# A change to a kernel

A Trainium2 kernel in raw Bass. Each change is traced through the code before it is run; then its result is given, and at the end why.

## The inputs

The reference program's inputs, by name, type and shape:

~~~text
x: float32 [4, 512, 512]
ctx_1024: float32 [4, 512, 256]
L0_xattn_in_proj_w: float32 [512, 256]
L0_xattn_conv_w: float32 [512, 4]
L0_xattn_conv_b: float32 [512]
L0_xattn_x_proj_w: float32 [48, 512]
L0_xattn_dt_proj_w: float32 [512, 16]
L0_xattn_dt_proj_b: float32 [512]
L0_xattn_A_log: float32 [512, 16]
L0_xattn_D: float32 [512]
L0_ffn_wa: float32 [512, 16]
L0_ffn_rg: float32 [16, 512, 256]
L0_ffn_rgb: float32 [16, 256]
L0_ffn_rw1: float32 [16, 512, 256]
L0_ffn_rb1: float32 [16, 256]
L0_ffn_rw2: float32 [16, 256, 512]
L0_ffn_rb2: float32 [16, 512]
L0_ffn_sg: float32 [2, 512, 256]
L0_ffn_sgb: float32 [2, 256]
L0_ffn_sw1: float32 [2, 512, 256]
L0_ffn_sb1: float32 [2, 256]
L0_ffn_sw2: float32 [2, 256, 512]
L0_ffn_sb2: float32 [2, 512]
~~~

## The kernel

This version passes the check below. Parts that the changes do not touch are left out, as marked.

~~~python
from contextlib import ExitStack
import concourse.bass as bass
from concourse import mybir
F32 = mybir.dt.float32
F32R = mybir.dt.float32r
I32 = mybir.dt.int32
U32 = mybir.dt.uint32
ALU = mybir.AluOpType
ACT = mybir.ActivationFunctionType
AX_X = mybir.AxisListType.X
P = 128
BANK = 512
B, L, D = 4, 512, 512
DM, DI, DS, DR, DC = 256, 512, 16, 16, 4
E, SH, F, TOPK = 16, 2, 256, 2
T = B * L
NT = T // P
LT = L // P
EC = DI // P
KC = D // P
MC = DM // P
FC = F // P
STEPS = B * DS
NBLK = (T * TOPK + E * (P - 1)) // P
SLOTS = 3
RING = 4
XD = DR + 2 * DS
EPS = 1e-5
def kernel_body(nc, x, ctx_t, in_proj_t, conv_w, conv_b, x_proj_t, dt_proj_t, dt_b,
                               a_log, d_skip, wa, r_up, r_b1, r_down, r_b2, s_up, s_bg, s_b1,
                               s_down, s_b2, out):
    xn_dram = nc.dram_tensor("xn_scratch", [T + P, D], F32, kind="Internal").ap()
    pair_dram = nc.dram_tensor("pair_of_slot", [NBLK * P, 2], F32, kind="Internal").ap()
    with ExitStack() as ctx:
        def sb(name, shape, dt=F32):
            return ctx.enter_context(nc.sbuf_tensor(name, shape, dt))
        def sem(name):
            return ctx.enter_context(nc.semaphore(name))
        ps = ctx.enter_context(nc.psum_tensor("ps", [P, 8, BANK], F32))
        r0 = sb("r0", [P, 10240])
        with ExitStack() as first:
# ... lines 42 to 48 stand in the diff
            n = 1
            for s in shape:
                n *= s
            v = region[:, start:start + n]
            if len(shape) == 2:
                v = v.rearrange("p (a b) -> p a b", b=shape[1])
            if len(shape) == 3:
                v = v.rearrange("p (a b c) -> p a b c", b=shape[1], c=shape[2])
            return v
        ctx_sb = view(rt, 0, MC, T)
        inp_sb = view(rt, MC * T, MC, DI)
        u = view(ru, 0, B, EC * L).rearrange("p b (e l) -> p b e l", l=L)
        delta = view(rd, 0, EC, T)
        du_t = view(rt, 0, NT, DI)
        x_dbl = view(rt, 3 * T, B, L)
        d_u = view(r0, 4096, 2, EC, L)
        no_rows = view(rd, 7680, D)
        conv = view(r0, 8192, 4, L)
        e_abs = view(r0, 0, 2, EC, L)
        one_e = view(r0, 4096, 2, EC, L)
        PROJ_BANK = DT_BANK = (0, 1, 4, 5)
        TURN_BANK = (6, 7, 2, 3)
# ... lines 71 to 80 left out
        gate = view(r0, 4096, EC, L)
        SIDE_BANK = (4, 5, 6, 7)
        x_head, x_rest = (tuple(view(split_d, (2 * i + part) * KC * L, KC, L) for i in range(2)) for part in range(2))
        sup_raw = view(ru, SH * KC * 2 * F, SH, KC * 2 * F).rearrange("p s (k f) -> p s k f", k=KC)
        sup_head, sup_rest = (view(split_u, part * SH * KC * 2 * F, SH, KC * 2 * F).rearrange("p s (k f) -> p s k f", k=KC)
                              for part in range(2))
        sdown_raw = view(rt, SH * FC * D, SH, FC * D).rearrange("p s (c d) -> p s c d", c=FC)
        sdown_head, sdown_rest = (view(split_t, part * SH * FC * D, SH, FC * D).rearrange("p s (c d) -> p s c d", c=FC)
                                  for part in range(2))
        sy_raw = view(rt, 2 * SH * FC * D + SH * FC * L, SH * FC, L)
        sy_head, sy_rest = (view(split_t, 2 * SH * FC * D + part * SH * FC * L, SH * FC, L) for part in range(2))
        def one_pass(ap):
            return ap.bitcast(F32R)
        UP = KC * 2 * F
        up_w = view(r0, 0, SLOTS, UP)
        b1_w = view(r0, SLOTS * UP, SLOTS, 2 * F)
        xg = view(r0, 10240 - RING * D, RING, D)
        B2_AT = EC * T - E // 2 * D
        UPS_AT = B2_AT + E * D
        LATE_AT = UPS_AT + 2 * 2 * UP
# ... lines 101 to 113 stand in the diff
        xproj_sb = sb("xproj_sb", [P, EC, XD])
        dtproj_sb = sb("dtproj_sb", [DR, DI])
        convw_sb = sb("convw_sb", [P, EC, DC])
        convb_sb = sb("convb_sb", [P, EC])
# ... lines 118 to 122 left out
        wa_raw = sb("wa_raw", [P, KC, E])
        wa_rest = sb("wa_rest", [P, KC, E])
        wa_head = sb("wa_head", [P, KC, E])
        sbg_sb = sb("sbg_sb", [P, SH, FC])
        sb1_sb = sb("sb1_sb", [P, SH, FC])
        sb2_sb = sb("sb2_sb", [P, SH, D])
# ... lines 129 to 144 left out
        wsum = sb("wsum", [P, NT])
        pair = sb("pair", [P, TOPK, NT, 2])
        pad_i = sb("pad_i", [NBLK, P], I32)
        iota_i = sb("iota_i", [P, 48], I32)
# ... lines 149 to 154 stand in the diff
        nblk = sb("nblk", [P, E])
        blk_end = sb("blk_end", [P, E])
        slot_base = sb("slot_base", [P, E])
        place = sb("place", [P, NT, E])
# ... lines 159 to 167 left out
        blk_f = sb("blk_f", [P, NBLK])
        blk_e = sb("blk_e", [P, NBLK], I32)
        blk_new = sb("blk_new", [P, NBLK])
        blk_run = sb("blk_run", [P, NBLK])
        blk_load = sb("blk_load", [P, NBLK], I32)
        blk_slot = sb("blk_slot", [P, NBLK], I32)
# ... lines 174 to 179 left out
        consts_zeroed consts_made dskip_made nega_made
# ... lines 181 to 183 left out
        decay_zeroed decay_ready bcol_ready dbut_ready dbut_made_a dbu_ready state_ready st_ready mac_done prod_made prod_added side_added
        x_even x_odd ln1_stat ln1_aggr ln1_var ln1_rstd ln1_ready gate_ready gt_ready gated x1_ready
        ln2_stat ln2_aggr ln2_var ln2_rstd xn_ready xnt_ready xnt_copied base_xn base_ready logits_ready
        xn_even_stored xn_odd_stored b2s_made
# ... lines 188 to 198 stand in the diff
            return tensor[:, bass.ds(t, 1)].rearrange("p o n -> p (o n)")
        def since(eng, semaphore, count):
            if not (isinstance(count, int) and count <= 0):
                eng.wait_ge(semaphore, count)
# ... lines 203 to 210 stand in the diff
        def _(sp):
            s = S
            sp.dma_start(inp_sb, in_proj_t).then_inc(s["loaded_first"], 16)
            sp.dma_start(convw_sb[:], conv_w).then_inc(s["loaded_first"], 16)
# ... lines 215 to 225 left out
            sp.dma_start(sb2_sb[:], s_b2.unsqueeze(0).to_broadcast([P, SH, D])).then_inc(s["loaded_shared"], 16)
# ... lines 227 to 233 left out
            for b in range(B):
                if b + 2 < B:
                    sp.wait_ge(s["x1_ready"], (b + 1) * LT)
                    sp.wait_ge(s["gate_ready"], (b + 1) * EC)
                    sp.dma_start(xb[b % 2], x[b + 2]).then_inc(s["x_odd" if b % 2 else "x_even"], 16)
                for lt in range(LT):
# ... lines 240 to 246 stand in the diff
            sp.wait_ge(s["xn_odd_stored"], 16 * NT // 2)
            def load(weights, r_weights, loaded, j, r):
                e = sp.value_load(blk_e[0:1, ds(j, 1)], min_val=0, max_val=E - 1)
                new = sp.value_load(blk_load[0:1, ds(j, 1)], min_val=0, max_val=1)
                slot_j = sp.value_load(blk_slot[0:1, ds(j, 1)], min_val=0, max_val=SLOTS - 1)
                sp.dma_start(weights[:, ds(slot_j, 1)], r_weights[ds(e, 1)].rearrange("e p n -> p e n"), cond=new).then_inc(s[f"{loaded}_{r}"], 16)
                if loaded == "down":
                    sp.dma_start(b1_w[:, ds(slot_j, 1)], r_b1[ds(e, 1)].unsqueeze(0).to_broadcast([P, 1, 2 * F]),
# ... lines 255 to 266 stand in the diff
                load_up(j, j)
            sp.wait_ge(s["sh_ready"], SH * FC * (B - 1))
            sp.dma_start(b2_all[:, E // 2:E], r_b2[E // 2:E].unsqueeze(0).to_broadcast([P, E // 2, D])).then_inc(s["loaded_b2"], 16)
            sp.wait_ge(s["ids_stored"], 16 * TOPK * NT)
            sp.dma_start(pair_r[:].rearrange("j p o -> j (p o)"),
                         pair_dram.rearrange("(j p) o -> j (p o)", p=P)).then_inc(s["ids_loaded"], 16)
            sp.wait_ge(s["sh_ready"], SH * FC * B)
            for j in range(SLOTS):
                load_down(j, j)
            sp.wait_ge(s["base_stored"], 16 * NT)
            sp.dma_start(b2_all[:, 0:E // 2], r_b2[0:E // 2].unsqueeze(0).to_broadcast([P, E // 2, D])).then_inc(s["loaded_b2"], 16)
            for j in range(1, RING):
                if j >= SLOTS:
                    load_down(j, j)
                load_up(j + 2, (j + 2) % RING)
            with sp.Fori(1, (NBLK - 2) // RING) as jj:
                for r in range(RING):
                    load_down(RING * jj + r, r)
                    load_up(RING * jj + r + 2, (r + 2) % RING)
# ... lines 286 to 290 left out
        def _(pool):
# ... lines 292 to 296 left out
            pool.iota(pad_i[:], [[1, P]], base=T, channel_multiplier=0).then_inc(s["consts_zeroed"], 1)
            pool.memset(minus_half[:], -0.5).then_inc(s["consts_zeroed"], 1)
            pool.wait_ge(s["consts_zeroed"], 6)
            pool.affine_select(out=ident[:], in_=ident[:], compare_op=ALU.not_equal, fill=1.0, base=0,
                               pattern=[[-1, P]], channel_multiplier=1).then_inc(s["consts_made"], 1)
            pool.affine_select(out=one_pass(before[:]), in_=ones[:], compare_op=ALU.is_gt, fill=0.0, base=0,
# ... lines 303 to 316 stand in the diff
                since(pool, s["dsk_ready"], LT * (b - 1))
                for ec in range(EC):
                    pool.tensor_scalar(d_u[:, b % 2, ec], u[:, b, ec], dskip_sb[:, ec:ec + 1], 1.0,
                                       ALU.mult, ALU.mult).then_inc(s["dskip_made"], 1)
            def less_lost(b):
# ... lines 322 to 324 left out
                pool.tensor_tensor(d, d, e_abs[:, b % 2], ALU.subtract).then_inc(s["relu_less"], 1)
            def delta_u(b):
# ... lines 327 to 329 left out
                pool.tensor_tensor(u[:, b], delta[:, :, b * L:(b + 1) * L], u[:, b], ALU.mult).then_inc(s["du_made"], 1)
# ... lines 331 to 344 left out
            def columns(b, step_pair):
                q = b * BPAIRS + step_pair
                since(pool, s["dbut_ready"], LAST * 2 * q)
                pool.tensor_copy(bcol[:], bc[:, b * LT:b * LT + LAST, ds(2 * step_pair + DR, 2)]).then_inc(s["bcol_ready"], 1)
            def turned_products(b, n, half, step_pair):
# ... lines 350 to 354 left out
                for lt in range(LAST):
                    pool.tensor_scalar(dbu_t[:, half, lt], du_t[:, b * LT + lt], bcol[:, lt, half:half + 1],
                                       1.0, ALU.mult, ALU.mult).then_inc(s["dbut_ready"], 1)
            def add_even(b, step_pair):
# ... lines 359 to 361 left out
                pool.tensor_tensor(acc[:, b * LT + LAST], acc[:, b * LT + LAST], prod[0], ALU.add).then_inc(s["prod_added"], 1)
# ... lines 363 to 419 left out
            def base(b):
                for lt in range(LT):
                    t = b * LT + lt
                    pool.wait_ge(s["xn_ready"], t + 1)
                    pool.tensor_tensor(acc[:, t], acc[:, t], xn[b % 2][:, lt], ALU.add).then_inc(s["base_xn"], 1)
                    pool.wait_ge(s["base_xn"], t + 1)
                    pool.tensor_tensor(acc[:, t], acc[:, t], sb2_sb[:, 0], ALU.add).then_inc(s["base_ready"], 1)
            def rest(to, value, head, made):
                pool.tensor_tensor(one_pass(to), value, head, ALU.subtract).then_inc(s[made], 1)
# ... lines 429 to 446 left out
            base(3)
            pool.wait_ge(s["slots_ready"], 1)
            pool.wait_ge(s["pair_made"], 1)
            pool.wait_ge(s["weights_ready"], TOPK)
            pool.wait_ge(s["id_zero"], 16)
            for k in range(TOPK):
                for t in range(NT):
                    pool.indirect_dma_start(out=pair_dram, out_offset=bass.IndirectOffsetOnAxis(slot[:, k, t:t + 1], 0),
                                            in_=pair[:, k, t, :], in_offset=None).then_inc(s["ids_stored"], 16)
            def store_base(t):
                pool.wait_ge(s["so_added"], t + 1)
                pool.dma_start(out[t * P:(t + 1) * P, :], acc[:, t]).then_inc(s["base_stored"], 16)
            for t in range(NT - LT):
                store_base(t)
            pool.wait_ge(s["ids_ready"], 1)
            pool.wait_ge(s["xn_even_stored"], 16 * NT // 2)
            pool.wait_ge(s["xn_odd_stored"], 16 * NT // 2)
            pool.wait_ge(s["pad_stored"], 16 * 2)
            def fetch(j):
# ... lines 466 to 487 stand in the diff
                j = i - BEHIND
# ... lines 489 to 496 stand in the diff
            pool.wait_ge(s["y_even"], 16 * ((NBLK + 1) // 2))
            pool.wait_ge(s["y_odd"], 16 * (NBLK // 2))
        @block.scalar
        def _(act):
# ... lines 501 to 516 left out
            def copy_x_dbl(b):
                act.wait_ge(s["xd_ready"], b + 1)
                act.copy(x_dbl[0:XD, b], ps[0:XD, 2]).then_inc(s["xd_copied"], 1)
# ... lines 520 to 523 left out
            def copy_d_u(t):
                act.wait_ge(s["dsk_ready"], t + 1)
                act.copy(acc[:, t], ps[:, 6 + t % 2]).then_inc(s["dsk_copied"], 1)
# ... lines 527 to 664 left out
            act.copy(one_pass(sup_head[:, 0]), sup_raw[:, 0]).then_inc(s["suph_made"], 1)
            act.copy(one_pass(sup_head[:, 1]), sup_raw[:, 1]).then_inc(s["suph_made"], 1)
# ... lines 667 to 669 left out
            act.copy(one_pass(sdown_head), sdown_raw).then_inc(s["sdh_made"], 1)
# ... lines 671 to 707 left out
                if i > 10:
                    hidden_heads(i - 1)
            hidden_heads(15)
# ... lines 711 to 736 stand in the diff
                    wait_apart(act, s["y_odd" if half else "y_even"], 16 * pair)
# ... lines 738 to 759 stand in the diff
            with act.Fori(1, (NBLK - 2) // RING) as jj:
                for r in range(RING):
                    step(RING * jj + r, jj, r)
            for j in range((NBLK - 2) // RING * RING, NBLK):
                step(j, j // RING, j % RING)
# ... lines 765 to 767 left out
        def _(dve):
            s = S
            for i in range(NT):
                dve.wait_ge(s["conv_first"], i + 1)
                c, ec = conv[:, i % 4], i % EC
                for back in range(1, DC):
                    if back > 1:
                        dve.wait_ge(s["conv_tap"], (DC - 2) * i + back - 1)
                    dve.scalar_tensor_tensor(
                        out=c[:, back:L], in0=ps[:, PROJ_BANK[i % 4], 0:L - back],
                        scalar=convw_sb[:, ec, DC - 1 - back:DC - back], in1=c[:, back:L],
                        op0=ALU.mult, op1=ALU.add).then_inc(s["conv_done" if back == DC - 1 else "conv_tap"], 1)
            def one_and_lost(b):
# ... lines 781 to 786 left out
                dve.tensor_scalar(one_b, e_b, 1.0, None, ALU.add).then_inc(s["onep_made"], 1)
                dve.wait_ge(s["onep_made"], b + 1)
                dve.scalar_tensor_tensor(out=e_b, in0=one_b, scalar=-1.0, in1=e_b, op0=ALU.add,
                                         op1=ALU.subtract).then_inc(s["lost_made"], 1)
            def relu(b):
                for ec in range(EC):
                    dve.wait_ge(s["abs_made"], b * EC + ec + 1)
                    dve.tensor_scalar(delta[:, ec, b * L:(b + 1) * L], ps[:, DT_BANK[ec]], dtb_sb[:, ec:ec + 1], 0.0,
                                      ALU.add, ALU.max).then_inc(s["relu_made"], 1)
            def add_logarithm(b):
# ... lines 797 to 799 left out
                dve.tensor_tensor(d, one_e[:, b % 2], d, ALU.add).then_inc(s["delta_ready"], 1)
            def delta_u(b):
# ... lines 802 to 804 left out
                dve.tensor_tensor(u[:, b], delta[:, :, b * L:(b + 1) * L], u[:, b], ALU.mult).then_inc(s["du_last"], 1)
# ... lines 806 to 877 left out
            def gate_and_add(b, tiles):
                for lt in tiles:
# ... lines 880 to 885 left out
                    dve.tensor_tensor(acc[:, t], ps[:, SIDE_BANK[lt]], acc[:, t], ALU.mult).then_inc(s["gated"], 1)
                    dve.wait_ge(s["gated"], t + 1)
                    dve.tensor_tensor(acc[:, t], acc[:, t], xb[b % 2][:, lt], ALU.add).then_inc(s["x1_ready"], 1)
# ... lines 889 to 892 left out
            def normed(b):
                dve.wait_ge(s["ln2_aggr"], LT * (b + 1))
                dve.tensor_scalar(var_eps2[:], meanvar2[:, :, 1], EPS, None, ALU.add).then_inc(s["ln2_var"], 1)
# ... lines 896 to 900 left out
                for lt in range(LT):
                    dve.tensor_scalar(xn[b % 2][:, lt], acc[:, b * LT + lt], meanvar2[:, lt, 0:1], rstd2[:, lt:lt + 1],
                                      ALU.subtract, ALU.mult).then_inc(s["xn_ready"], 1)
            def token_rests(b):
                for lt in range(LT):
                    t = b * LT + lt
                    dve.wait_ge(s["xnt_copied"], t + 1)
                    cols = slice(lt * P, (lt + 1) * P)
                    dve.tensor_tensor(one_pass(x_rest[b % 2][:, :, cols]), ps[:, SIDE_BANK[lt]].rearrange("p (k n) -> p k n", n=P),
                                      x_head[b % 2][:, :, cols], ALU.subtract).then_inc(s["xr_made"], 1)
            def hidden_rests(i):
                q = i % (SH * FC)
                dve.wait_ge(s["syh_made"], i + 1)
                dve.tensor_tensor(one_pass(sy_rest[:, q]), sy_raw[:, q], sy_head[:, q], ALU.subtract).then_inc(s["syr_made"], 1)
            def hidden_shared(i):
                q = i % (SH * FC)
                dve.wait_ge(s["sg_ready"], i + 1)
                since(dve, s["so_ready"], LT * (i // (SH * FC)))
                dve.scalar_tensor_tensor(out=sy_raw[:, q], in0=ps[:, 2 * (i % 2) + 1],
                                         scalar=sb1_sb[:, q // FC, q % FC:q % FC + 1], in1=sg[:, i % 2],
                                         op0=ALU.add, op1=ALU.mult).then_inc(s["sy_ready"], 1)
            def add_shared(b, tiles):
                for lt in tiles:
                    t = b * LT + lt
                    dve.wait_ge(s["so_ready"], t + 1)
# ... lines 926 to 932 stand in the diff
                dve.wait_ge(s["top_made"], NT)
                for t in range(NT):
                    dve.max_index(topi[:, t], top[:, t], aff[:, t]).then_inc(s["topi_made"], 1)
# ... lines 936 to 943 left out
                dve.tensor_tensor(one_pass(member[:]), hot[:, 0], hot[:, 1], ALU.add).then_inc(s["member_made"], 1)
            def weigh_pairs():
                dve.tensor_tensor(wsum[:], top[:, :, 0], top[:, :, 1], ALU.add).then_inc(s["wsum_made"], 1)
# ... lines 947 to 949 left out
                dve.tensor_copy(pair[:, :, :, 0], tok_f[:].unsqueeze(1).to_broadcast([P, TOPK, NT])).then_inc(s["pair_made"], 1)
                for k in range(TOPK):
                    dve.tensor_tensor(pair[:, k, :, 1], top[:, :, k], wsum[:], ALU.mult).then_inc(s["weights_ready"], 1)
            def place_pairs():
                dve.wait_ge(s["count_ready"], 1)
                dve.tensor_scalar(cnt_blk[:], ps[:, SIDE_BANK[0], 0:E], 1.0 / P, None, ALU.mult).then_inc(s["cnt_made"], 1)
                dve.wait_ge(s["cnt_made"], 1)
                dve.tensor_tensor(full[:], cnt_blk[:].unsqueeze(2).to_broadcast([P, E, E]),
                                  iota_f[:, 0:E].unsqueeze(1).to_broadcast([P, E, E]), ALU.is_gt).then_inc(s["full_made"], 1)
                dve.wait_ge(s["full_made"], 1)
                dve.tensor_reduce(nblk[:], full[:], AX_X, ALU.add).then_inc(s["nblk_made"], 1)
                dve.wait_ge(s["nblk_made"], 1)
                dve.tensor_tensor_scan(blk_end[:], ones[:, 0:E], nblk[:], 0.0, ALU.mult, ALU.add).then_inc(s["nblk_made"], 1)
                dve.wait_ge(s["nblk_made"], 2)
                dve.tensor_tensor(slot_base[:], blk_end[:], nblk[:], ALU.subtract).then_inc(s["base_made"], 1)
                dve.wait_ge(s["base_made"], 1)
                dve.wait_ge(s["rank_ready"], 1)
                dve.scalar_tensor_tensor(out=place[:], in0=slot_base[:].unsqueeze(1).to_broadcast([P, NT, E]),
                                         scalar=float(P), in1=ps[:, SIDE_BANK[1], 0:NT * E].rearrange("p (t e) -> p t e", e=E),
                                         op0=ALU.mult, op1=ALU.add).then_inc(s["place_made"], 1)
                dve.wait_ge(s["place_made"], 1)
                for k in range(TOPK):
                    dve.tensor_tensor(picked[:, k], hot[:, k], place[:], ALU.mult).then_inc(s["picked_made"], 1)
                dve.wait_ge(s["picked_made"], TOPK)
                dve.tensor_reduce(slot_f[:], picked[:], AX_X, ALU.add).then_inc(s["slotf_made"], 1)
                dve.wait_ge(s["slotf_made"], 1)
                dve.tensor_copy(slot[:], slot_f[:]).then_inc(s["slots_ready"], 1)
            def list_blocks():
                dve.tensor_tensor(blk_cmp[:], blk_end[:].unsqueeze(1).to_broadcast([P, NBLK, E]),
                                  iota_f[:, 0:NBLK].unsqueeze(2).to_broadcast([P, NBLK, E]), ALU.is_le).then_inc(s["blkc_made"], 1)
                dve.wait_ge(s["blkc_made"], 1)
                dve.tensor_reduce(blk_f[:], blk_cmp[:], AX_X, ALU.add).then_inc(s["blkc_made"], 1)
                dve.wait_ge(s["blkc_made"], 2)
                dve.tensor_scalar(blk_e[:], blk_f[:], float(E - 1), None, ALU.min).then_inc(s["blkm_made"], 1)
                dve.wait_ge(s["blkm_made"], 1)
                dve.memset(blk_new[:, 0:1], 1.0).then_inc(s["new_made"], 1)
# ... lines 986 to 991 stand in the diff
                turn = iota_f[:, SLOTS:SLOTS * rounds + 1:SLOTS]
                dve.tensor_tensor(blk_cmp[:, :, 0:rounds], blk_run[:].unsqueeze(2).to_broadcast([P, NBLK, rounds]),
                                  turn.unsqueeze(1).to_broadcast([P, NBLK, rounds]), ALU.is_ge).then_inc(s["run_made"], 1)
                dve.wait_ge(s["run_made"], 2)
                dve.tensor_reduce(blk_f[:], blk_cmp[:, :, 0:rounds], AX_X, ALU.add).then_inc(s["run_made"], 1)
                dve.wait_ge(s["run_made"], 3)
                dve.scalar_tensor_tensor(out=blk_slot[:], in0=blk_f[:], scalar=-float(SLOTS), in1=blk_run[:],
                                         op0=ALU.mult, op1=ALU.add).then_inc(s["blocks_ready"], 1)
# ... lines 1000 to 1049 left out
            add_shared(2, every)
            for i in range(12, 16):
                hidden_shared(i)
                hidden_rests(i)
# ... lines 1054 to 1074 stand in the diff
                dve.wait_ge(s["hg_ready"], j + 1)
                dve.wait_ge(s["hb_ready"], j + 1)
                dve.tensor_tensor(hy[:, half], hg[:, half], hb[:, half, F:2 * F], ALU.mult).then_inc(s["hy_ready"], 1)
            def add_bias(j, half):
                e = dve.value_load(blk_e[0:1, ds(j, 1)], min_val=0, max_val=E - 1)
# ... lines 1080 to 1120 stand in the diff
        def _(pe):
            s = S
            def project_in(b):
                pe.wait_ge(s[f"ctx_{b}"], 16)
                for ec in range(EC):
                    i = b * EC + ec
                    since(pe, s["conv_done"], i - 3)
                    for mc in range(MC):
                        mm = pe.matmul(ps[:, PROJ_BANK[i % 4]], inp_sb[:, mc, ec * P:(ec + 1) * P],
                                       ctx_sb[:, mc, b * L:(b + 1) * L], start=(mc == 0), stop=(mc == MC - 1))
                    mm.then_inc(s["proj_ready"], 1)
            def project_x(b):
                pe.wait_ge(s["u_ready"], EC * (b + 1))
                since(pe, s["xd_copied"], b)
                for ec in range(EC):
                    mm = pe.matmul(ps[0:XD, 2], xproj_sb[:, ec, :], u[:, b, ec],
                                   start=(ec == 0), stop=(ec == EC - 1))
                mm.then_inc(s["xd_ready"], 1)
                for lt in range(LT):
# ... lines 1140 to 1142 left out
                    for ec in range(EC):
                        mm = pe.transpose(ps[:, 6 + t % 2, ec * P:(ec + 1) * P], d_u[:, b % 2, ec, lt * P:(lt + 1) * P], ident[:])
                    mm.then_inc(s["dsk_ready"], 1)
                    if lt == 1:
                        pe.wait_ge(s["xd_copied"], b + 1)
                        since(pe, s["bc_copied"], b)
                        for i in range(LT):
                            mm = pe.transpose(ps[:, 3, i * XD:(i + 1) * XD], x_dbl[0:XD, b, i * P:(i + 1) * P], ident[0:XD, 0:XD])
                        mm.then_inc(s["bc_ready"], 1)
# ... lines 1152 to 1157 left out
            def turn_du(b):
# ... lines 1159 to 1165 left out
                for lt in range(LT):
                    t = b * LT + lt
                    since(pe, s["dut_copied_v" if lt % 2 else "dut_copied_a"], 2 * (b - 1) + lt // 2 + 1)
                    for ec in range(EC):
                        mm = pe.transpose(ps[:, TURN_BANK[lt], ec * P:(ec + 1) * P], u[:, b, ec, lt * P:(lt + 1) * P], ident[:])
# ... lines 1171 to 1190 left out
            def products(k, half):
                pe.wait_ge(s["dbut_ready"], LAST * (k + 1))
                pe.wait_ge(s["dbut_made_a"], k + 1)
                for ec in range(EC):
                    since(pe, s["state_ready"], EC * (k - 1) + ec + 1)
                    for lt in range(LT):
                        mm = pe.transpose(ps[:, ec, lt * P:(lt + 1) * P], dbu_t[:, half, lt, ec * P:(ec + 1) * P], ident[:])
                    mm.then_inc(s["dbu_ready"], 1)
            def states(q, odd):
                k = 2 * q + odd
                pe.wait_ge(s["state_ready"], EC * (k + 1))
                for lt in range(LT):
# ... lines 1203 to 1210 left out
                    for ec in range(EC):
                        mm = pe.transpose(ps[:, 4 + lt, ec * P:(ec + 1) * P], state[:, odd, ec, lt * P:(lt + 1) * P], ident[:])
# ... lines 1213 to 1222 left out
            def turn_gates(b):
# ... lines 1224 to 1228 left out
                for lt in range(LT):
                    for ec in range(EC):
                        mm = pe.transpose(ps[:, SIDE_BANK[lt], ec * P:(ec + 1) * P], gate[:, ec, lt * P:(lt + 1) * P], ident[:])
                    mm.then_inc(s["gt_ready"], 1)
            def turn_normed(b):
# ... lines 1234 to 1237 left out
                for lt in range(LT):
                    pe.wait_ge(s["xn_ready"], b * LT + lt + 1)
                    for kc in range(KC):
                        mm = pe.transpose(ps[:, SIDE_BANK[lt], kc * P:(kc + 1) * P], xn[b % 2][:, lt, kc * P:(kc + 1) * P], ident[:])
                    mm.then_inc(s["xnt_ready"], 1)
            def split_product(to, operands, first=True, last=True):
                n = len(operands)
                for i, (l_head, l_rest, r_head, r_rest) in enumerate(operands):
                    pe.matmul(to, one_pass(l_head), one_pass(r_head), start=(first and i == 0), stop=False)
                    pe.matmul(to, one_pass(l_head), one_pass(r_rest), start=False, stop=False)
                    mm = pe.matmul(to, one_pass(l_rest), one_pass(r_head), start=False,
                                   stop=(last and i == n - 1))
                return mm
# ... lines 1251 to 1265 left out
            def up_shared(i):
                b, q = i // (SH * FC), i % (SH * FC)
                e, fc = q // FC, q % FC
# ... lines 1269 to 1271 left out
                for part in range(2):
                    col = part * F + fc * P
                    mm = split_product(ps[:, 2 * (i % 2) + part],
# ... lines 1275 to 1277 left out
            def down_shared(b, tiles=range(LT)):
# ... lines 1279 to 1283 left out
                for lt in tiles:
# ... lines 1285 to 1287 left out
                    for q in range(SH * FC):
                        pe.wait_ge(s["syr_made"], SH * FC * b + q + 1)
                        mm = split_product(ps[:, 6 + lt % 2],
# ... lines 1291 to 1293 left out
            def count_and_rank():
                pe.wait_ge(s["member_made"], 1)
                for t in range(NT):
                    mm = pe.matmul(ps[:, SIDE_BANK[0], 0:E], one_pass(ones[:]), one_pass(member[:, t]), start=(t == 0), stop=(t == NT - 1))
                mm.then_inc(s["count_ready"], 1)
                pe.matmul(ps[:, SIDE_BANK[1], 0:NT * E], one_pass(before[:]), one_pass(member[:].rearrange("p t e -> p (t e)")), start=True, stop=False)
                for t in range(NT - 1):
                    mm = pe.matmul(ps[:, SIDE_BANK[1], (t + 1) * E:NT * E], one_pass(ones[:]),
# ... lines 1302 to 1345 left out
            pe.wait_ge(s["place_made"], 1)
            pe.wait_ge(s["ids_loaded"], 16)
            for o in range(2):
# ... lines 1349 to 1399 stand in the diff
            with pe.Fori(1, (NBLK - 2) // RING) as jj:
                for r in range(RING):
# ... lines 1402 to 1413 stand in the diff
    import numpy as np
    w = w.reshape(*w.shape[:-2], n, P, w.shape[-1])
    return np.swapaxes(w, -3, -2)
def kernel(**inputs):
# ... lines 1418 to 1421 left out
    laid = {
        "x": i["x"].reshape(B, LT, P, D).transpose(0, 2, 1, 3),
# ... lines 1424 to 1431 left out
        "d_skip": _columns(i["D"], EC),
# ... lines 1433 to 1453 left out
~~~

## The check

Each version is built for the chip and then run in the instruction-level simulator with its race detector on. The run must end, and the outputs must be finite and agree with the reference within bounds. A version can fail by a data race, a semaphore race, a deadlock, NaN or inf, wrong values, a read of memory that it has not written, or a refusal by the build. The simulator fills memory that was never written with NaN and refuses most reads of bytes that still belong to an earlier tile. The race detector takes semaphore waits and drains, with what follows from them, as order. Queue order serves between TensorE's matmuls and transposes, except in the row-tile case below; on another engine it does not order a compute instruction's write after an earlier compute instruction's read, whatever the distance. It also counts as data races, when nothing orders them, two engines on one PSUM bank and 32-partition quadrant, reads included; two matmuls from different row tiles of one tiling mode into one bank and quadrant; and two Pool instructions in which different Q7 cores both read or both write the same 16 partitions, the cores being counted from each operand's start partition. A wait on an engine's compute instruction covers its earlier compute instructions. Most reads of SBUF or PSUM bytes last written under another tensor's name are refused, padding included.

## Change 1, to the kernel above

~~~diff
--- before.py
+++ after.py
@@ -42,7 +42,7 @@
             mem = first.enter_context(nc.sbuf_tensor("mem", [P, 3 * EC * T], F32))
             acc = first.enter_context(nc.sbuf_tensor("acc", [P, NT, DI], F32))
         split = sb("split", [P, 3 * EC * T])
-        split_acc = sb("split_acc", [P, NT * DI])
+        acc_again = sb("acc_again", [P, NT * DI])
         ru, rd, rt = (mem[:, i * EC * T:(i + 1) * EC * T] for i in range(3))
         split_u, split_d, split_t = (split[:, i * EC * T:(i + 1) * EC * T] for i in range(3))
         def view(region, start, *shape):
@@ -101,13 +101,10 @@
         down_w = view(mem, 0, SLOTS, FC * D).rearrange("p s (c d) -> p s c d", c=FC)
         hb = view(mem, SLOTS * FC * D, 2, 2 * F)
         b2_all = view(mem, B2_AT, E, D)
-        up_head, up_rest = (view(split, UPS_AT, 2, 2, UP)[:, :, part] for part in range(2))
-        up_part = (slice(0, 3 * UP // 8), slice(3 * UP // 8, UP))
-        xg_head, xg_rest = (view(split, LATE_AT + part * 2 * D, 2, D) for part in range(2))
-        hy_head, hy_rest = (view(split, LATE_AT + 4 * D + part * 2 * F, 2, F) for part in range(2))
+        xgt = view(mem, LATE_AT, 2, D)
+        hyt = view(mem, LATE_AT + 4 * D, 2, F)
         hg = view(mem, LATE_AT + 4 * D + 4 * F, 2, F)
         hy = view(mem, LATE_AT + 4 * D + 6 * F, 2, F)
-        dw_head, dw_rest = (view(split_acc, part * RING * FC * D, RING, FC * D) for part in range(2))
         ident = sb("ident", [P, P])
         before = sb("before", [P, P])
         ones = sb("ones", [P, P])
@@ -149,6 +146,10 @@
         iota_f = sb("iota_f", [P, 48])
         tok_i = sb("tok_i", [P, NT], I32)
         tok_f = sb("tok_f", [P, NT])
+        half_i = sb("half_i", [P, 2 * ((NBLK + 3) // 2)], I32)
+        half_f = sb("half_f", [P, 2 * ((NBLK + 3) // 2)])
+        blk_bar = sb("blk_bar", [P, NBLK])
+        blk_wait = sb("blk_wait", [P, NBLK], I32)
         hot = sb("hot", [P, TOPK, NT, E])
         member = sb("member", [P, NT, E])
         full = sb("full", [P, E, E])
@@ -188,11 +189,11 @@
         aff_ready top_made topi_made topf_made hot_made member_made rank_ready count_ready
         cnt_made full_made nblk_made base_made place_made picked_made slotf_made slots_ready
         wsum_made weights_ready
-        blkc_made blkm_made new_made run_made blocks_ready pair_made ids_stored ids_loaded idst_ready ids_ready
+        blkc_made blkm_made new_made bar_made run_made blocks_ready pair_made ids_stored ids_loaded idst_ready ids_ready
         base_stored pad_stored
         sh_ready sg_ready sy_ready syh_made syr_made suph_made supr_made sdh_made sdr_made wah_made war_made xr_made scores_ready scores_copied logits_copied so_ready so_added
         up_0 up_1 up_2 up_3 down_0 down_1 down_2 down_3 xg_0 xg_1 xg_2 xg_3 xgt_ready xgt_copied h_ready
-        hb_ready hg_ready hy_ready hyt_ready hyt_copied hyr_made xgr_made uph_made upr_made_v upr_made_p dwh_made dwr_made o_ready yb_ready y_ready y_even y_odd
+        hb_ready hg_ready hy_ready hyt_ready hyt_copied o_ready yb_ready y_ready y_even y_odd
         """.split()
         S = {n: sem(n) for n in names}
         def tile(tensor, t):
@@ -203,8 +204,10 @@
         def wait_apart(eng, semaphore, count):
             eng.wait_ge(semaphore, count)
             eng.sem_inc(S["waits_passed"], 1)
-        def up_raw(slot_j, which):
-            return up_w[:, bass.ds(slot_j, 1), up_part[which]].rearrange("p o n -> p (o n)")
+        def up_weights(slot_j, kc):
+            return up_w[:, bass.ds(slot_j, 1), kc * 2 * F:(kc + 1) * 2 * F].rearrange("p o n -> p (o n)")
+        def down_weights(slot_j, fc):
+            return down_w[:, bass.ds(slot_j, 1), fc].rearrange("p o d -> p (o d)")
         block = ctx.enter_context(nc.Block())
         ds = bass.ds
         @block.sync
@@ -240,7 +243,7 @@
                     t = b * LT + lt
                     sp.wait_ge(s["xn_ready"], t + 1)
                     sp.dma_start(xn_dram[t * P:(t + 1) * P, :], xn[b % 2][:, lt, :]).then_inc(s["xn_odd_stored" if b % 2 else "xn_even_stored"], 16)
-            sp.wait_ge(s["blocks_ready"], 2)
+            sp.wait_ge(s["blocks_ready"], 3)
             sp.wait_ge(s["base_ready"], NT)
             sp.wait_ge(s["xnt_ready"], NT)
             sp.wait_ge(s["xn_even_stored"], 16 * NT // 2)
@@ -255,12 +258,11 @@
                                  cond=new).then_inc(s[f"down_{r}"], 16)
             def load_up(j, r):
                 if not isinstance(j, int) or j >= SLOTS:
-                    wait_apart(sp, s["upr_made_v"], j - SLOTS + 1)
-                    wait_apart(sp, s["upr_made_p"], j - SLOTS + 1)
+                    wait_apart(sp, s["h_ready"], j - SLOTS + 1)
                 load(up_w, r_up, "up", j, r)
             def load_down(j, r):
                 if not isinstance(j, int) or j >= SLOTS:
-                    wait_apart(sp, s["dwr_made"], j - SLOTS + 1)
+                    wait_apart(sp, s["o_ready"], j - SLOTS + 1)
                     wait_apart(sp, s["hb_ready"], j - SLOTS + 1)
                 load(down_w, r_down, "down", j, r)
             for j in range(SLOTS):
@@ -303,14 +305,16 @@
                                pattern=[[1, P]], channel_multiplier=-1).then_inc(s["consts_made"], 1)
             pool.iota(iota_i[:], [[1, 48]], base=0, channel_multiplier=0).then_inc(s["consts_made"], 1)
             pool.iota(tok_i[:], [[P, NT]], base=0, channel_multiplier=1).then_inc(s["consts_made"], 1)
+            pool.iota(half_i[:], [[16, (NBLK + 3) // 2], [0, 2]], base=-16, channel_multiplier=0).then_inc(s["consts_made"], 1)
             pool.tensor_copy(pair_r[:, :, 0], pad_i[:]).then_inc(s["consts_made"], 1)
-            pool.wait_ge(s["consts_made"], 5)
+            pool.wait_ge(s["consts_made"], 6)
             pool.dma_start(xn_dram[T:T + P, :], no_rows).then_inc(s["pad_stored"], 16)
             pool.dma_start(out[T:T + P, :], no_rows).then_inc(s["pad_stored"], 16)
             pool.dma_start(pair_dram.rearrange("(j p) o -> j (p o)", p=P),
                            pair_r[:].rearrange("j p o -> j (p o)")).then_inc(s["id_zero"], 16)
             pool.tensor_copy(iota_f[:], iota_i[:]).then_inc(s["consts_made"], 1)
             pool.tensor_copy(tok_f[:], tok_i[:]).then_inc(s["consts_made"], 1)
+            pool.tensor_copy(half_f[:], half_i[:]).then_inc(s["consts_made"], 1)
             pool.wait_ge(s["loaded_scan"], 16 * 5)
             for b in range(B):
                 pool.wait_ge(s["u_ready"], EC * (b + 1))
@@ -466,22 +470,14 @@
                 pool.indirect_dma_start(out=xg[:, j % RING], out_offset=None, in_=xn_dram,
                                         in_offset=bass.IndirectOffsetOnAxis(ids[:, j:j + 1], 0)).then_inc(
                                             s[f"xg_{j % RING}"], 16)
-            def rest_of_up(j):
-                slot_j = pool.value_load(blk_slot[0:1, j:j + 1], min_val=0, max_val=SLOTS - 1)
-                pool.wait_ge(s["uph_made"], 2 * j + 2)
-                pool.tensor_tensor(one_pass(up_rest[:, j % 2, up_part[1]]), up_raw(slot_j, 1), up_head[:, j % 2, up_part[1]],
-                                   ALU.subtract).then_inc(s["upr_made_p"], 1)
             for j in range(RING):
                 fetch(j)
-            rest_of_up(0)
             for t in range(NT - LT, NT):
                 store_base(t)
             pool.wait_ge(s["ids_ready"], 2)
             pool.wait_ge(s["base_stored"], 16 * NT)
             BEHIND = 4
             for i in range(NBLK + BEHIND):
-                if 0 < i < NBLK:
-                    rest_of_up(i)
                 if i + RING < NBLK:
                     pool.wait_ge(s["xgt_ready"], i + 1)
                     fetch(i + RING)
@@ -489,8 +485,11 @@
                 if j < 0:
                     continue
                 pool.wait_ge(s["y_ready"], j + 1)
-                if j > 0:
-                    pool.wait_ge(s["y_even" if j % 2 else "y_odd"], 16 * ((j + 1) // 2))
+                if 0 < j < 3:
+                    pool.wait_ge(s["y_even" if j % 2 else "y_odd"], 16)
+                elif j >= 3:
+                    landed = pool.value_load(blk_wait[0:1, j:j + 1], min_val=16, max_val=16 * NBLK)
+                    wait_apart(pool, s["y_even" if j % 2 else "y_odd"], landed)
                 pool.indirect_dma_start(out=out, out_offset=bass.IndirectOffsetOnAxis(ids[:, j:j + 1], 0),
                                         in_=y_sb[:, j % 2], in_offset=None, compute_op=ALU.add).then_inc(
                                             s["y_odd" if j % 2 else "y_even"], 16)
@@ -711,26 +710,14 @@
             def turn_tokens(j, half):
                 act.wait_ge(s["xgt_ready"], j + 1)
                 since(act, s["h_ready"], j - 1)
-                act.copy(one_pass(xg_head[:, half]), ps[:, 4 + half]).then_inc(s["xgt_copied"], 1)
+                act.copy(xgt[:, half], ps[:, 4 + half]).then_inc(s["xgt_copied"], 1)
             def hidden_gate(j, half):
                 act.wait_ge(s["hb_ready"], j + 1)
                 act.activation(hg[:, half], hb[:, half, 0:F], ACT.Gelu).then_inc(s["hg_ready"], 1)
             def turn_hidden(j, half):
                 act.wait_ge(s["hyt_ready"], j + 1)
-                act.copy(one_pass(hy_head[:, half]), ps[:, 2 + half, 0:F]).then_inc(s["hyt_copied"], 1)
-            def up_heads(j, r, round_):
-                slot_j = act.value_load(blk_slot[0:1, ds(j, 1)], min_val=0, max_val=SLOTS - 1)
-                if not isinstance(j, int) or j >= 2:
-                    wait_apart(act, s["h_ready"], j - 1)
-                wait_apart(act, s[f"up_{r}"], 16 * (round_ + 1))
-                for which in range(2):
-                    act.copy(one_pass(up_head[:, r % 2, up_part[which]]), up_raw(slot_j, which)).then_inc(s["uph_made"], 1)
-            def down_heads(j, r, round_):
-                slot_j = act.value_load(blk_slot[0:1, ds(j, 1)], min_val=0, max_val=SLOTS - 1)
-                if not isinstance(j, int) or j >= RING:
-                    wait_apart(act, s["o_ready"], j - RING + 1)
-                wait_apart(act, s[f"down_{r}"], 2 * 16 * (round_ + 1))
-                act.copy(one_pass(dw_head[:, r]), down_w[:, ds(slot_j, 1)].rearrange("p o c d -> p (o c d)")).then_inc(s["dwh_made"], 1)
+                since(act, s["o_ready"], j - 1)
+                act.copy(hyt[:, half], ps[:, 2 + half, 0:F]).then_inc(s["hyt_copied"], 1)
             def block_result(j, half, pair):
                 act.wait_ge(s["yb_ready"], j + 1)
                 if not (isinstance(pair, int) and pair <= 0):
@@ -738,22 +725,14 @@
                 act.activation(y_sb[:, half], yb[:, half], ACT.Copy, scale=row_w[:, ds(j, 1)]).then_inc(s["y_ready"], 1)
             def step(j, round_, r):
                 hidden_gate(j, r % 2)
-                if not isinstance(j, int) or j + 2 < NBLK:
-                    up_heads(j + 2, (r + 2) % RING, round_ + (r + 2) // RING)
-                if not isinstance(j, int) or j + 1 < NBLK:
-                    down_heads(j + 1, (r + 1) % RING, round_ + (r + 1) // RING)
                 if not isinstance(j, int) or j >= 2:
                     block_result(j - 2, r % 2, (RING // 2) * round_ + (r - 2) // 2)
                 turn_hidden(j, r % 2)
                 if not isinstance(j, int) or j + 3 < NBLK:
                     turn_tokens(j + 3, (r + 1) % 2)
-            up_heads(0, 0, 0)
             act.wait_ge(s["so_ready"], NT)
             turn_tokens(0, 0)
             turn_tokens(1, 1)
-            up_heads(1, 1, 0)
-            act.wait_ge(s["base_stored"], 16 * NT)
-            down_heads(0, 0, 0)
             turn_tokens(2, 0)
             for j in range(RING):
                 step(j, 0, j)
@@ -926,7 +905,7 @@
                     dve.wait_ge(s["base_ready"], t + 1)
                     dve.tensor_tensor(acc[:, t], ps[:, 6 + lt % 2], acc[:, t], ALU.add).then_inc(s["so_added"], 1)
             def pick_experts():
-                dve.wait_ge(s["consts_made"], 7)
+                dve.wait_ge(s["consts_made"], 9)
                 dve.wait_ge(s["aff_ready"], 1)
                 for t in range(NT):
                     dve.max(top[:, t], aff[:, t]).then_inc(s["top_made"], 1)
@@ -986,6 +965,11 @@
                 dve.tensor_tensor(blk_new[:, 1:NBLK], blk_e[:, 1:NBLK], blk_e[:, 0:NBLK - 1], ALU.not_equal).then_inc(s["new_made"], 1)
                 dve.wait_ge(s["new_made"], 2)
                 dve.tensor_copy(blk_load[:], blk_new[:]).then_inc(s["blocks_ready"], 1)
+                dve.scalar_tensor_tensor(out=blk_bar[:], in0=blk_f[:], scalar=float(E) - 0.5, in1=blk_new[:],
+                                         op0=ALU.is_gt, op1=ALU.max).then_inc(s["bar_made"], 1)
+                dve.wait_ge(s["bar_made"], 1)
+                dve.scalar_tensor_tensor(out=blk_wait[:], in0=blk_bar[:], scalar=16.0, in1=half_f[:, 1:NBLK + 1],
+                                         op0=ALU.mult, op1=ALU.add).then_inc(s["blocks_ready"], 1)
                 dve.tensor_tensor_scan(blk_run[:], ones[:, 0:NBLK], blk_new[:], -1.0, ALU.mult, ALU.add).then_inc(s["run_made"], 1)
                 dve.wait_ge(s["run_made"], 1)
                 rounds = (E - 1) // SLOTS
@@ -1054,21 +1038,15 @@
             dve.wait_ge(s["idst_ready"], 1)
             dve.tensor_copy(ids[:], ps[:, SIDE_BANK[0], 0:NBLK]).then_inc(s["ids_ready"], 1)
             dve.tensor_copy(row_w[:], ps[:, SIDE_BANK[0], NBLK:2 * NBLK]).then_inc(s["ids_ready"], 1)
-            dve.wait_ge(s["blocks_ready"], 2)
+            dve.wait_ge(s["blocks_ready"], 3)
             def slot_of(j):
                 return dve.value_load(blk_slot[0:1, ds(j, 1)], min_val=0, max_val=SLOTS - 1)
-            def rest_of_up(j, half, slot_j):
-                dve.wait_ge(s["uph_made"], 2 * j + 1)
-                dve.tensor_tensor(one_pass(up_rest[:, half, up_part[0]]), up_raw(slot_j, 0), up_head[:, half, up_part[0]],
-                                  ALU.subtract).then_inc(s["upr_made_v"], 1)
-            rest_of_up(0, 0, slot_of(0))
             add_shared(3, every)
-            def rest_of_tokens(j, half):
-                dve.wait_ge(s["xgt_copied"], j + 1)
-                dve.tensor_tensor(one_pass(xg_rest[:, half]), ps[:, 4 + half], xg_head[:, half], ALU.subtract).then_inc(s["xgr_made"], 1)
-            def hidden_bias(j, half, slot_j):
-                dve.wait_ge(s["dwh_made"], j + 1)
+            def hidden_bias(j, half, slot_j, round_, r):
+                dve.wait_ge(s[f"down_{r}"], 2 * 16 * (round_ + 1))
                 dve.wait_ge(s["h_ready"], j + 1)
+                since(dve, s["hg_ready"], j - 1)
+                since(dve, s["hy_ready"], j - 1)
                 dve.tensor_tensor(hb[:, half], ps[:, half], tile(b1_w, slot_j), ALU.add).then_inc(s["hb_ready"], 1)
             def hidden(j, half):
                 since(dve, s["hyt_ready"], j - 1)
@@ -1080,41 +1058,21 @@
                 since(dve, s["y_ready"], j - 1)
                 dve.wait_ge(s["o_ready"], j + 1)
                 dve.tensor_tensor(yb[:, half], ps[:, 6 + half], tile(b2_all, e), ALU.add).then_inc(s["yb_ready"], 1)
-            def rest_of_hidden(j, half):
-                dve.wait_ge(s["hyt_copied"], j + 1)
-                dve.tensor_tensor(one_pass(hy_rest[:, half]), ps[:, 2 + half, 0:F], hy_head[:, half], ALU.subtract).then_inc(s["hyr_made"], 1)
-            def rest_of_down(j, r, slot_j):
-                dve.wait_ge(s["dwh_made"], j + 1)
-                dve.tensor_tensor(one_pass(dw_rest[:, r]), down_w[:, ds(slot_j, 1)].rearrange("p o c d -> p (o c d)"),
-                                  dw_head[:, r], ALU.subtract).then_inc(s["dwr_made"], 1)
-            def step(j, r):
+            def step(j, round_, r):
                 slot_j = slot_of(j)
-                if not isinstance(j, int) or j + 2 < NBLK:
-                    slot_next = slot_of(j + 2)
-                hidden_bias(j, r % 2, slot_j)
-                if not isinstance(j, int) or j >= 1:
-                    rest_of_hidden(j - 1, (r - 1) % 2)
-                if not isinstance(j, int) or j + 2 < NBLK:
-                    rest_of_tokens(j + 2, r % 2)
+                hidden_bias(j, r % 2, slot_j, round_, r)
                 hidden(j, r % 2)
                 if not isinstance(j, int) or j >= 2:
                     add_bias(j - 2, r % 2)
-                if not isinstance(j, int) or j + 2 < NBLK:
-                    rest_of_up(j + 2, r % 2, slot_next)
-                rest_of_down(j, r, slot_j)
-            rest_of_tokens(0, 0)
-            rest_of_tokens(1, 1)
-            rest_of_up(1, 1, slot_of(1))
             for j in range(RING):
                 if j == 2:
                     dve.wait_ge(s["loaded_b2"], 16 * 2)
-                step(j, j)
+                step(j, 0, j)
             with dve.Fori(1, (NBLK - 2) // RING) as jj:
                 for r in range(RING):
-                    step(RING * jj + r, r)
+                    step(RING * jj + r, jj, r)
             for j in range((NBLK - 2) // RING * RING, NBLK):
-                step(j, j % RING)
-            rest_of_hidden(NBLK - 1, (NBLK - 1) % 2)
+                step(j, j // RING, j % RING)
             for j in range(NBLK - 2, NBLK):
                 add_bias(j, j % 2)
         @block.tensor
@@ -1349,51 +1307,50 @@
                 mm = pe.transpose(ps[:, SIDE_BANK[0], o * NBLK:(o + 1) * NBLK], pair_r[:, :, o], ident[0:NBLK, 0:NBLK])
             mm.then_inc(s["idst_ready"], 1)
             down_shared(3)
-            pe.wait_ge(s["blocks_ready"], 2)
+            pe.wait_ge(s["blocks_ready"], 3)
             pe.wait_ge(s["sy_ready"], SH * FC * B)
             pe.wait_ge(s["ids_ready"], 2)
             pe.wait_ge(s["so_added"], NT)
             def turn_tokens(j, r, round_):
                 pe.wait_ge(s[f"xg_{r}"], 16 * (round_ + 1))
-                since(pe, s["xgr_made"], j - 1)
+                since(pe, s["xgt_copied"], j - 1)
                 for kc in range(KC):
                     mm = pe.transpose(ps[:, 4 + r % 2, kc * P:(kc + 1) * P], xg[:, r, kc * P:(kc + 1) * P], ident[:])
                 mm.then_inc(s["xgt_ready"], 1)
-            def up(j, r):
-                pe.wait_ge(s["xgr_made"], j + 1)
-                pe.wait_ge(s["upr_made_v"], j + 1)
-                pe.wait_ge(s["upr_made_p"], j + 1)
+            def up(j, r, round_):
+                slot_j = pe.value_load(blk_slot[0:1, ds(j, 1)], min_val=0, max_val=SLOTS - 1)
+                pe.wait_ge(s["xgt_copied"], j + 1)
+                pe.wait_ge(s[f"up_{r}"], 16 * (round_ + 1))
                 since(pe, s["hb_ready"], j - 1)
-                h = r % 2
-                mm = split_product(ps[:, h], [(xg_head[:, h, kc * P:(kc + 1) * P], xg_rest[:, h, kc * P:(kc + 1) * P],
-                                               up_head[:, h, kc * 2 * F:(kc + 1) * 2 * F],
-                                               up_rest[:, h, kc * 2 * F:(kc + 1) * 2 * F]) for kc in range(KC)])
+                for kc in range(KC):
+                    mm = pe.matmul(ps[:, r % 2], xgt[:, r % 2, kc * P:(kc + 1) * P], up_weights(slot_j, kc),
+                                   start=(kc == 0), stop=(kc == KC - 1))
                 mm.then_inc(s["h_ready"], 1)
             def turn_hidden(j, r):
                 pe.wait_ge(s["hy_ready"], j + 1)
-                since(pe, s["hyr_made"], j - 1)
+                since(pe, s["hyt_copied"], j - 1)
                 for fc in range(FC):
                     mm = pe.transpose(ps[:, 2 + r % 2, fc * P:(fc + 1) * P], hy[:, r % 2, fc * P:(fc + 1) * P], ident[:])
                 mm.then_inc(s["hyt_ready"], 1)
-            def down(j, r):
-                pe.wait_ge(s["hyr_made"], j + 1)
-                pe.wait_ge(s["dwr_made"], j + 1)
+            def down(j, r, round_):
+                slot_j = pe.value_load(blk_slot[0:1, ds(j, 1)], min_val=0, max_val=SLOTS - 1)
+                pe.wait_ge(s["hyt_copied"], j + 1)
+                pe.wait_ge(s[f"down_{r}"], 2 * 16 * (round_ + 1))
                 since(pe, s["yb_ready"], j - 1)
-                mm = split_product(ps[:, 6 + r % 2],
-                                   [(hy_head[:, r % 2, fc * P:(fc + 1) * P], hy_rest[:, r % 2, fc * P:(fc + 1) * P],
-                                     dw_head[:, r, fc * D:(fc + 1) * D], dw_rest[:, r, fc * D:(fc + 1) * D])
-                                    for fc in range(FC)])
+                for fc in range(FC):
+                    mm = pe.matmul(ps[:, 6 + r % 2], hyt[:, r % 2, fc * P:(fc + 1) * P], down_weights(slot_j, fc),
+                                   start=(fc == 0), stop=(fc == FC - 1))
                 mm.then_inc(s["o_ready"], 1)
             def step(j, round_, r):
-                up(j + 1, (r + 1) % RING)
+                up(j + 1, (r + 1) % RING, round_ + (r + 1) // RING)
                 turn_hidden(j, r)
                 if not isinstance(j, int) or j + 3 < NBLK:
                     turn_tokens(j + 3, (r + 3) % RING, round_ + (r + 3) // RING)
                 if not isinstance(j, int) or j >= 1:
-                    down(j - 1, (r - 1) % RING)
+                    down(j - 1, (r - 1) % RING, round_ + (r - 1) // RING)
             turn_tokens(0, 0, 0)
             turn_tokens(1, 1, 0)
-            up(0, 0)
+            up(0, 0, 0)
             turn_tokens(2, 2, 0)
             for j in range(RING):
                 step(j, 0, j)
@@ -1402,12 +1359,13 @@
                     step(RING * jj + r, jj, r)
             for j in range((NBLK - 2) // RING * RING, NBLK - 2):
                 step(j, j // RING, j % RING)
-            up(NBLK - 1, (NBLK - 1) % RING)
-            turn_hidden(NBLK - 2, (NBLK - 2) % RING)
-            down(NBLK - 3, (NBLK - 3) % RING)
-            turn_hidden(NBLK - 1, (NBLK - 1) % RING)
-            down(NBLK - 2, (NBLK - 2) % RING)
-            down(NBLK - 1, (NBLK - 1) % RING)
+            last = NBLK - 1
+            up(last, last % RING, last // RING)
+            turn_hidden(last - 1, (last - 1) % RING)
+            down(last - 2, (last - 2) % RING, (last - 2) // RING)
+            turn_hidden(last, last % RING)
+            down(last - 1, (last - 1) % RING, (last - 1) // RING)
+            down(last, last % RING, last // RING)
 def _columns(v, n):
     return v.reshape(n, P).T
 def _rows(w, n):
~~~

### Trace

1. Hunks in order.
- `split_acc` becomes `acc_again`, same size.
- The `up_head/up_rest/xg_*/hy_*/dw_*` views go; `xgt` and `hyt` appear as views of `mem`.
- New tensors `half_i`, `half_f`, `blk_bar`, `blk_wait`.
- Semaphores: `bar_made` added, the split ones removed.
- `up_weights` and `down_weights` replace `up_raw`.
- SP waits `blocks_ready` 3; loads gate on `h_ready`, or on `o_ready` with `hb_ready`.
- Pool gets one more iota and one more copy, loses `rest_of_up`, and scatters behind a loaded count `landed`.
- ACT writes `xgt`/`hyt` and loses the heads and the `base_stored` wait.
- DVE waits `consts_made` 9, makes `blk_bar`/`blk_wait`, and loses the rests.
- PE does plain fp32 matmuls on slot-indexed weights, banks 0-1 and 6-7.

2. Space and addresses. `EC * T` = 8192, `B2_AT` = 4096, `UPS_AT` = 12288, `UP` = 2048, `LATE_AT` = 20480. So `xgt` is 20480..21504, `hyt` 22528..23040, `hg` 23552..24064, `hy` 24064..24576, and `mem` ends at 24576. No new view overlaps another. The four new tensors' rows are (50+50+47+47)*4 = 776 bytes; the total cannot be formed from the printed lines.

3. Is `xgt` or `hyt` written over live bytes? In `rt` offsets `xgt` is 4096..5120, inside `sy_head`; `hyt` is 6144..6656, inside `sy_rest`/`sy_raw`. ACT runs `act.wait_ge(s["so_ready"], NT)` before `turn_tokens(0, 0)`, so every `down_shared` matmul has read them. PE then reads them under the name `mem`, fully rewritten by ACT (512 and 256 columns), behind `xgt_copied` and `hyt_copied`. The other-name rule is met.

4. Constants count. Pool increments `consts_made` for ident, before, `iota_i`, `tok_i`, `half_i`, `pair_r`: 6, and waits 6. The three copies make 9, and DVE waits 9 before `list_blocks` can read `half_f`. The iota has 25*2 = 50 values for 50 columns. Waiters in left-out lines cannot be seen; ident and `before` keep places 1 and 2.

5. `blocks_ready`: `blk_load` is 1, `blk_wait` 2, `blk_slot` 3. SP, DVE and PE all wait 3. Pool reads `blk_wait` after `ids_ready` 2, a later DVE increment provided `list_blocks` runs before the ids copy; that call is left out, but the former Pool load of `blk_slot` stood behind the same wait. Is the later overwrite of `blk_f` ordered after `blk_bar` reads it? `dve.wait_ge(s["bar_made"], 1)` closes this.

6. Values of `blk_wait`. `half_f[k]` = -16 + 16*(k//2), read at k = j+1. For j=3: 16, or 32 barred. For j=46: 16*23-16 = 352, or 368. The old count was 16*((j+1)//2): 32 and 368. So barred equals the old wait and unbarred is one scatter less. For j≥3 the range is 16..368, within `min_val=16, max_val=16 * NBLK`.

7. Can unbarred scatters j-1 and j add to one row? Unbarred means `blk_new` is 0 and `blk_f` is not above 15.5, so the same live expert as j-1. A token picks an expert once, so rows differ. Padding rows T+p occur only in an expert's last block or after the end; the following block is barred by `blk_new` or by `is_gt`. The Trainium skill's DMA page warns that an accumulate beside another access of the same bytes loses writes; here the bytes differ.

8. What else is in flight at j? `block_result(j)` waits for its parity to reach 16*(j//2), so j-2 has landed before `y_ready` j+1; `block_result(j-1)` likewise covers j-3. Only j-1 can be in flight. Would the detector count whole-tensor overlap? The passing code issues 32 unordered indirect writes into `pair_dram` with distinct rows, which suggests it goes by rows, though those do not accumulate. This stays a small risk.

9. Semaphore race at `landed`? Unbarred j=3 waits `y_even` 16. Scatter 2 was issued only after `block_result(2)` saw `y_even` 16, so block 0 alone met that count. Barred waits need everything issued on that semaphore so far. Neither wait is ambiguous.

10. Weight loads. `load_up(j)` waits `h_ready` j-2: blocks up to j-3 have been read. Slot run%3 was last used by a run at least three blocks back. `load_down(j)` waits `o_ready` j-2 and `hb_ready` j-2, covering PE on `down_w` and DVE on `b1_w`. For `down_r`, the load of j+4 comes after `o_ready` and `hb_ready` j+2, so both waits for j have passed; `up_r` likewise with `h_ready` j+2. DVE and PE both wait 32*(round+1), both DMAs in full.

11. Rounds. In PE `step` with r=0, `down(j-1)` gets r=3 and `round_ + (-1)//4` = round-1. With r=3, `up(j+1)` gets r=0 and round+1. NBLK = 47, so the loop covers 4..43, step 44 does up(45) and down(43), and the tail does up(46), down(44), down(45), down(46). All 47 blocks are covered.

12. Deadlock? SP order is up3 (h_ready 1), up4 (2), down3 (o_ready 1, hb 1), up5 (3). PE does up(1) in step 0, up(2) and down(0) in step 1, up(3) in step 2, so each gate opens before its load is needed. In the middle, `load_down(20)` needs down(17), in step 18, and is needed by hb(20) in step 20. ACT `turn_hidden(j)` needs `o_ready` j-1, from down(j-2) in step j-1. Pool's fetch(j+3) sits behind scatter j-6, which step j-4 fed. Nothing circles.

13. Reuse of small buffers. `hb` at j waits `hg_ready` j-1 and `hy_ready` j-1, both of its readers. ACT's `hg` write waits `hb_ready` j+1, which follows `hy_ready` j-1. `xgt` waits `h_ready` j-1, `hyt` waits `o_ready` j-1. Banks 4-5 and 2-3 are rewritten after `xgt_copied` and `hyt_copied` j-1, banks 0-1 and 6-7 after `hb_ready` and `yb_ready` j-1. No bank has two engines at once.

14. Operands. Both matmuls take fp32 128x128 stationary and 512-column moving operands into one bank, start on the first chunk and stop on the last. Full fp32 should not widen the error against the head-and-rest sum. The removed `base_stored` wait guarded `dw_head` over `acc`; nothing now writes `acc_again`, and SP and Pool keep their own waits.

15. Weighing: no fault was found. The riskiest new access is the pair of unordered scatter-adds into `out`, closed by `blk_bar` with the distinct rows inside one expert. The remaining doubts are the detector's view of it and unseen lines. The forecast is that the version passes.

Verdict before the run: it passes the check (chance of passing: 80 in 100).

### Result

The version passed the check. It also gave the right result on a Trainium2 chip.

## Why change 1 passed

A near version failed with a data race:

~~~text
RaceCondition: Single-core race (core 0)
READ(out) without proper synchronization with prior op WRITE(out) that updates y_even to 320, but this READ only waited on y_even >= 304. Both are SDMA packets (numbered per (queue, engine) ring, over the whole run, in the order their producers registered them): prior is packet #136 on SWDGE queue 0 (qPoolDynamic) engine 9; current is packet #137 on SWDGE queue 0 (qPoolDynamic) engine 9: same ring (engine 9), but no packet from #136 up to (not including) #137 carries DMB, and a bit on the later packet itself orders nothing before it. Remedy: DMB on the earlier packet (or one between them) if t [cut]
[cut]
~~~

From that version to this one:

~~~diff
--- before.py
+++ after.py
@@ -149,4 +149,5 @@
         half_i = sb("half_i", [P, 2 * ((NBLK + 3) // 2)], I32)
         half_f = sb("half_f", [P, 2 * ((NBLK + 3) // 2)])
+        blk_bar = sb("blk_bar", [P, NBLK])
         blk_wait = sb("blk_wait", [P, NBLK], I32)
         hot = sb("hot", [P, TOPK, NT, E])
@@ -189,5 +190,5 @@
         cnt_made full_made nblk_made base_made place_made picked_made slotf_made slots_ready
         wsum_made weights_ready
-        blkc_made blkm_made new_made run_made blocks_ready pair_made ids_stored ids_loaded idst_ready ids_ready
+        blkc_made blkm_made new_made bar_made run_made blocks_ready pair_made ids_stored ids_loaded idst_ready ids_ready
         base_stored pad_stored
         sh_ready sg_ready sy_ready syh_made syr_made suph_made supr_made sdh_made sdr_made wah_made war_made xr_made scores_ready scores_copied logits_copied so_ready so_added
@@ -965,5 +966,8 @@
                 dve.wait_ge(s["new_made"], 2)
                 dve.tensor_copy(blk_load[:], blk_new[:]).then_inc(s["blocks_ready"], 1)
-                dve.scalar_tensor_tensor(out=blk_wait[:], in0=blk_new[:], scalar=16.0, in1=half_f[:, 1:NBLK + 1],
+                dve.scalar_tensor_tensor(out=blk_bar[:], in0=blk_f[:], scalar=float(E) - 0.5, in1=blk_new[:],
+                                         op0=ALU.is_gt, op1=ALU.max).then_inc(s["bar_made"], 1)
+                dve.wait_ge(s["bar_made"], 1)
+                dve.scalar_tensor_tensor(out=blk_wait[:], in0=blk_bar[:], scalar=16.0, in1=half_f[:, 1:NBLK + 1],
                                          op0=ALU.mult, op1=ALU.add).then_inc(s["blocks_ready"], 1)
                 dve.tensor_tensor_scan(blk_run[:], ones[:, 0:NBLK], blk_new[:], -1.0, ALU.mult, ALU.add).then_inc(s["run_made"], 1)
~~~

The easiest place to break was a scatter-add into `out` issued while its predecessor is still in flight. Unbarred, block j waits for one scatter fewer on the other parity; that is safe only if blocks j-1 and j name different rows. Live blocks of one expert do, since a token picks an expert once. Blocks past the end do not: `pad_i` gives T..T+127 to every block's empty places, so padding positions repeat those rows.

The near version barred only on `blk_new`. Past the end `blk_e` is clamped to `E - 1`, so consecutive padding blocks, or padding after expert 15's last block, have `blk_new` 0. Its message fits block 39: `half_f[40]` is -16 + 16*20 = 304, the count waited on, while block 38, the twentieth even scatter, raises `y_even` to 320. The pair 38/39 is inferred from those counts.

This version takes `blk_f` > 15.5, true past the end where `blk_f` is 16, or `blk_new`, so that wait becomes 320. `bar_made` orders `blk_bar` before `blk_wait` is formed. The deciding rule, from the Trainium skill's DMA page and in line with the message: an accumulate reads its destination and writes later, so another access to those bytes must wait for its semaphore.

The trace in hindsight. Step 7 decided it: it named the padding rows and both halves of the bar. Steps 6, 8 and 9 supply the counts, which recount correctly. One false phrase, in step 5: the old Pool load of `blk_slot` "stood behind the same wait"; `rest_of_up(0)` was issued before the `ids_ready` 2 wait, behind `ids_ready` 1 only. The new `blk_wait` load does stand behind 2. Step 5 also rested on the left-out call of `list_blocks`, and step 2 on a space total that cannot be formed. Step 8's doubt, whether the detector judges scatters by rows, is likely settled: this version passed with the bar lifted inside an expert, though the printed result does not show which blocks were unbarred.

To carry over. When a wait between accumulating indirect scatters is relaxed because their rows differ, check the padding and past-the-end blocks too: clamped expert ids can make them look like one expert while they share the same padding rows.
